# A change to a kernel

A Trainium2 kernel in raw Bass. Each change is traced through the code before it is run; then its result is given, and at the end why.

## The inputs

The reference program's inputs, by name, type and shape:

~~~text
x: float32 [16, 128, 128]
ctx_1024: float32 [16, 128, 128]
L0_xattn_igate_w: float32 [8, 384]
L0_xattn_igate_b: float32 [8]
L0_xattn_fgate_w: float32 [8, 384]
L0_xattn_fgate_b: float32 [8]
L0_xattn_ln_scale: float32 [128]
L0_ffn_k0: bool [256, 512]
L0_ffn_k1: bool [512, 512]
L0_ffn_k2: bool [512, 128]
L0_ffn_s0: float32 []
L0_ffn_s1: float32 []
L0_ffn_s2: float32 []
~~~

## The kernel

This version passes the check below.

~~~python
from contextlib import ExitStack
import concourse.bass as bass
from concourse import mybir
F32 = mybir.dt.float32
F16 = mybir.dt.float16
U8 = mybir.dt.uint8
ALU = mybir.AluOpType
ACT = mybir.ActivationFunctionType
B, S, D = 16, 128, 128
NH = 8
DH = D // NH
GB = 4
NG = B // GB
FG = 2
NF = B // FG
FFN_LAG = 5
SLOTS = B + FFN_LAG + 2
F = 512
FT = F // 128
FU = 2
FB = 3
LAST = 2 * FT // FU
VW = 32
ONE = DH
TOK = FG * S
XR = 3 * GB
LN_EPS = 1e-5
EPS = 1e-6
LOWEST = -3.0e38
DIRECT = 2
NEVER = 1e30
QK_SCALE = 1.0 / DH ** 0.5
X2_SCALE = 2.0 ** 12
W0_SCALE = 2.0 ** -4
W1_SCALE = 2.0 ** -9
OUT_SCALE = 8.0 / (X2_SCALE * W0_SCALE * W1_SCALE)
def ffn_of_slot(n):
    f, r = divmod(n - FFN_LAG, FG)
    early, late = (([(f - 1, 3)], [(f, 0), (f, 1)]), ([(f - 1, LAST)], [(f, 2)]))[r]
    return tuple([(i, m) for i, m in part if 0 <= i < NF] for part in (early, late))
SUMS = [at for n in range(SLOTS) for part in ffn_of_slot(n) for at in part]
HIDDEN_SUMS = [at for at in SUMS if at[1] < LAST]
def sums_to(f, m):
    return SUMS.index((f, m)) + 1
def hidden_to(f, m):
    return HIDDEN_SUMS.index((f, m)) + 1
def xattn_ffn(nc, x, ctx_in, igate_w, igate_b, fgate_w, fgate_b, ln_scale, k0, k1, k2, s0, s1, s2, running_max, out):
    with ExitStack() as stack:
        def sb(name, shape, dt=F32):
            return stack.enter_context(nc.sbuf_tensor(name, shape, dt))
        def ps(name, shape, dt=F32):
            return stack.enter_context(nc.psum_tensor(name, shape, dt))
        def sem(name):
            return stack.enter_context(nc.semaphore(name))
        ident = sb("ident", [128, 128])
        ident16 = sb("ident16", [128, 128], F16)
        gate_rows = sb("gate_rows", [2 * NH, 3 * D])
        wq = sb("wq", [128, 2, VW])
        wkv = sb("wkv", [128, 2, VW])
        bias_in = sb("bias_in", [NH, 2])
        gate_b = sb("gate_b", [128, 2])
        lns = sb("lns", [128, D])
        above = sb("above", [128, S])
        minus_half = sb("minus_half", [128, 1])
        s_in = sb("s_in", [128, 3])
        s_work = sb("s_work", [128, 8])
        k0_in = sb("k0_in", [128, 2, F], U8)
        k1_in = sb("k1_in", [128, FT, F], U8)
        k2_in = sb("k2_in", [128, FT, D], U8)
        w0 = sb("w0", [128, F], F16)
        w1 = sb("w1", [128, FT, F], F16)
        w2 = sb("w2", [128, FT, D], F16)
        xs = sb("xs", [128, B, D])
        cs_in = sb("cs_in", [128, B, D])
        vals = sb("vals", [128, 2, GB, NH, VW])
        xn = sb("xn", [128, 2 * GB, D])
        st_q = sb("st_q", [128, GB, 6])
        mv_q = sb("mv_q", [128, GB, 2])
        ve_q = sb("ve_q", [128, GB])
        rs_q = sb("rs_q", [128, GB])
        qcT = sb("qcT", [128, 2, GB, 2, S])
        q_heads = sb("q_heads", [128, 2, GB, NH, S])
        f_min = sb("f_min", [128, S])
        f_abs = sb("f_abs", [128, S])
        f_exp = sb("f_exp", [128, S])
        f_ln = sb("f_ln", [128, S])
        cumf = sb("cumf", [128, S])
        a_row = sb("a_row", [128, S])
        max_row = sb("max_row", [128, 2, S])
        m_row = sb("m_row", [128, S])
        aT = sb("aT", [128, 2, GB, VW])
        em = sb("em", [128, 2, GB, VW])
        maxb = sb("maxb", [128, 2, GB, NH, S])
        dmat = sb("dmat", [128, 2, NH, S])
        cmat = sb("cmat", [128, 2, NH, S])
        oT = sb("oT", [128, 2, 2, S])
        den = sb("den", [128, 2, NH])
        hatt = sb("hatt", [128, 2, D])
        st_h = sb("st_h", [128, 2, 6])
        mv_h = sb("mv_h", [128, 2, 2])
        ve_h = sb("ve_h", [128, 2])
        rs_h = sb("rs_h", [128, 2])
        hsc = sb("hsc", [128, 2, D])
        x1 = sb("x1", [128, XR, D])
        st_x = sb("st_x", [128, 2, 6])
        mv_x = sb("mv_x", [128, 2, 2])
        ve_x = sb("ve_x", [128, 2])
        rs_x = sb("rs_x", [128, 2])
        x2 = sb("x2", [128, 2, D])
        x2p = sb("x2p", [128, 2, 2, D], F16)
        x2T = sb("x2T", [128, 2, 2, TOK], F16)
        h1 = sb("h1", [128, FT, 2, TOK], F16)
        h2 = sb("h2", [128, FT, 2, TOK], F16)
        outb = sb("outb", [128, 2, FG, D])
        pG = ps("pG", [128, 4, S])
        pS = ps("pS", [128, NH, S])
        pO = ps("pO", [128, 4, S])
        pX = ps("pX", [128, 2, 2, TOK], F16)
        pF = [ps(f"pF{i}", [128, 2, TOK], F32) for i in range(FB)]
        ctx_loaded = [sem(f"ctx_loaded{g}") for g in range(NG)]
        x_loaded = [sem(f"x_loaded{g}") for g in range(NG)]
        gatew_loaded = sem("gatew_loaded")
        ffnw_loaded = sem("ffnw_loaded")
        lns_loaded = sem("lns_loaded")
        consts_ready = sem("consts_ready")
        q_heads_cleared = sem("q_heads_cleared")
        cleared = sem("cleared")
        gatew_turned = sem("gatew_turned")
        gatew_ready = sem("gatew_ready")
        ffnw_ready = sem("ffnw_ready")
        q_stats = sem("q_stats")
        q_rstd = sem("q_rstd")
        xn_ready = sem("xn_ready")
        vals_ready = sem("vals_ready")
        turned = sem("turned")
        turned_out = sem("turned_out")
        gates_ready = sem("gates_ready")
        f_min_ready = sem("f_min_ready")
        f_ln_ready = sem("f_ln_ready")
        max_ready = sem("max_ready")
        m_ready = sem("m_ready")
        am_turned = sem("am_turned")
        am_ready = sem("am_ready")
        max_stored = sem("max_stored")
        max_spread = [[sem(f"max_spread{p}{j}") for j in range(GB)] for p in range(2)]
        heads_spread = [sem(f"heads_spread{p}") for p in range(2)]
        scores_ready = sem("scores_ready")
        exp_ready = sem("exp_ready")
        direct_spread = sem("direct_spread")
        direct_masked = sem("direct_masked")
        masked = sem("masked")
        c_ready = sem("c_ready")
        pv_ready = sem("pv_ready")
        oT_ready = sem("oT_ready")
        o_turned = sem("o_turned")
        o_read = sem("o_read")
        h_stats = sem("h_stats")
        h_centre = sem("h_centre")
        h_rstd = sem("h_rstd")
        x_stats = sem("x_stats")
        x_rstd = sem("x_rstd")
        x1_ready = sem("x1_ready")
        x2_ready = sem("x2_ready")
        x2_high = sem("x2_high")
        x2_low = sem("x2_low")
        x2_turned = sem("x2_turned")
        x2T_ready = sem("x2T_ready")
        ffn_sums = sem("ffn_sums")
        ffn_high = sem("ffn_high")
        ffn_low = sem("ffn_low")
        out_ready = sem("out_ready")
        out_stored = [sem(f"out_stored{p}") for p in range(2)]
        dve_own = sem("dve_own")
        act_own = sem("act_own")
        pool_own = sem("pool_own")
        def group_rows(dram, g):
            return dram[GB * g:GB * (g + 1)].rearrange("b s d -> s b d")
        def ffn_place(f, m):
            return pF[SUMS.index((f, m)) % FB][:, :]
        def hidden(f, m, part):
            tile = FU * m % FT
            return (h1 if m < LAST // 2 else h2)[:, tile:tile + FU, part]
        def store(sp, f):
            sp.wait_ge(out_ready, f + 1)
            sp.dma_start(out[FG * f:FG * (f + 1)].rearrange("b s d -> s b d"),
                         outb[:, f % 2]).then_inc(out_stored[f % 2], 16)
        block = stack.enter_context(nc.Block())
        @block.sync
        def _(sp):
            def load_x(g):
                sp.dma_start(xs[:, GB * g:GB * (g + 1)], group_rows(x, g)).then_inc(x_loaded[g], 16)
            def load_ctx(g):
                sp.dma_start(cs_in[:, GB * g:GB * (g + 1)], group_rows(ctx_in, g)).then_inc(ctx_loaded[g], 16)
            load_x(0)
            for n, bias in enumerate((igate_b, fgate_b)):
                sp.dma_start(bias_in[:, n:n + 1], bias.rearrange("(h a) -> h a", a=1)).then_inc(gatew_loaded, 16)
            load_x(1)
            load_ctx(1)
            for k_dram, k_in in ((k0, k0_in), (k1, k1_in), (k2, k2_in)):
                sp.dma_start(k_in[:, :, :], k_dram.rearrange("(c p) n -> p c n", p=128)).then_inc(ffnw_loaded, 16)
            load_x(2)
            def spread_heads(g):
                sp.wait_ge(q_heads_cleared, g % 2 + 1)
                if g >= 2:
                    sp.wait_ge(scores_ready, 2 * GB * (g - 1))
                sp.wait_ge(turned_out, 2 * (g + 1))
                for h in range(NH):
                    sp.dma_start(q_heads[DH * h:DH * (h + 1), g % 2, :, h],
                                  qcT[DH * h:DH * (h + 1), g % 2, :, 0]).then_inc(heads_spread[g % 2], 16)
            for g in range(NG):
                spread_heads(g)
                p = g % 2
                sp.wait_ge(max_ready, g + 1)
                sp.dma_start(running_max[g], max_row[:, p, :]).then_inc(max_stored, 16)
                sp.wait_ge(max_stored, 16 * (g + 1))
                if g >= 2:
                    sp.wait_ge(exp_ready, GB * (g - 1))
                for j in range(DIRECT if g == 0 else 0, GB):
                    sp.dma_start(maxb[:, p, j],
                                 running_max[g:g + 1, 32 * j:32 * j + NH].broadcast_to([128, NH, S])).then_inc(max_spread[p][j], 16)
                if g == 0:
                    load_ctx(2)
                    load_x(3)
                    load_ctx(3)
            for f in range(NF):
                store(sp, f)
            for p in range(2):
                sp.wait_ge(out_stored[p], 16 * (NF // 2))
        @block.tensor
        def _(pe):
            def turn(g, part):
                if part == 1:
                    pe.wait_ge(ctx_loaded[g], 16)
                    if g >= 1:
                        pe.wait_ge(am_ready, g)
                else:
                    pe.wait_ge(xn_ready, GB * (g + 1))
                    pe.wait_ge(turned_out, 2 * g + 1)
                for n in range(GB * g, GB * (g + 1)):
                    last = pe.transpose(pG[:, n % GB], cs_in[:, n] if part == 1 else xn[:, n % (2 * GB)], ident[:, :])
                last.then_inc(turned, 1)
            def gates(g):
                if g == 0:
                    pe.wait_ge(gatew_ready, 1)
                pe.wait_ge(turned_out, 2 * (g + 1))
                for n in range(2):
                    for part, w in enumerate((wq, wkv)):
                        for j in range(GB):
                            last = pe.matmul(pG[32 * j:32 * j + VW, n], w[:, n, :], qcT[:, g % 2, j, part],
                                             start=(part == 0), stop=(part == 1))
                last.then_inc(gates_ready, 1)
            def turn_am(g):
                pe.wait_ge(m_ready, g + 1)
                pe.transpose(pG[:, 2], a_row[:, :], ident[:, :])
                pe.transpose(pG[:, 3], m_row[:, :], ident[:, :]).then_inc(am_turned, 1)
            def spread_max(n):
                pe.wait_ge(max_ready, 1)
                if n >= 1:
                    pe.wait_ge(direct_masked, n)
                for h in range(NH):
                    last = pe.matmul(pF[h // 4][:, h % 4 // 2, S * (h % 2):S * (h % 2 + 1)],
                                     ident[:, 32 * n + h:32 * n + h + 1].broadcast_to([128, 128]),
                                     max_row[:, 0], start=True, stop=True)
                last.then_inc(direct_spread, 1)
            def scores(n):
                g, j = divmod(n, GB)
                if j == 0:
                    pe.wait_ge(heads_spread[g % 2], 16 * NH * (g // 2 + 1))
                for half in range(2):
                    if n >= 1:
                        pe.wait_ge(c_ready, 2 * (n - 1) + half + 1)
                    pe.matmul(pS[:, 4 * half:4 * half + 4].rearrange("p h s -> p (h s)"), qcT[:, g % 2, j, 1],
                              q_heads[:, g % 2, j, 4 * half:4 * half + 4].rearrange("p h s -> p (h s)"),
                              start=True, stop=True).then_inc(scores_ready, 1)
            def weigh(n):
                pe.wait_ge(vals_ready, n + 1)
                if n >= 1:
                    pe.wait_ge(o_read, n)
                for half in range(2):
                    pe.wait_ge(c_ready, 2 * n + half + 1)
                    for i in range(4):
                        h = 4 * half + i
                        last = pe.matmul(pO[32 * i:32 * i + VW, half], vals[:, n // GB % 2, n % GB, h],
                                         cmat[:, n % 2, h], start=True, stop=True)
                last.then_inc(pv_ready, 1)
            def turn_o(n):
                pe.wait_ge(oT_ready, n + 1)
                for half in range(2):
                    last = pe.transpose(pO[:, 2 + half], oT[:, n % 2, half], ident[:, :])
                last.then_inc(o_turned, 1)
            def turn_x2(n):
                f, j = divmod(n, FG)
                if j == 0 and f >= 2:
                    pe.wait_ge(x2T_ready, f - 1)
                pe.wait_ge(x2_high, n + 1)
                pe.wait_ge(x2_low, n + 1)
                for part in range(2):
                    last = pe.transpose(pX[:, f % 2, part, S * j:S * (j + 1)], x2p[:, n % 2, part], ident16[:, :])
                last.then_inc(x2_turned, 1)
            def ffn(f, m):
                at = SUMS.index((f, m))
                if at >= FB:
                    f_before, m_before = SUMS[at - FB]
                    if m_before == LAST:
                        pe.wait_ge(out_ready, f_before + 1)
                    else:
                        pe.wait_ge(ffn_low, hidden_to(f_before, m_before))
                bank = ffn_place(f, m)
                if m == LAST:
                    pe.wait_ge(ffn_low, hidden_to(f, LAST - 1))
                    for j in range(FG):
                        for k in range(FT):
                            for part in range(2):
                                last = pe.matmul(bank[:, 0, D * j:D * (j + 1)], h2[:, k, part, S * j:S * (j + 1)],
                                                 w2[:, k], start=(k == 0 and part == 0),
                                                 stop=(k == FT - 1 and part == 1))
                    last.then_inc(ffn_sums, 1)
                    return
                for u in range(FU):
                    tile = (FU * m + u) % FT
                    columns = slice(128 * tile, 128 * (tile + 1))
                    if m < LAST // 2:
                        if m == 0:
                            pe.wait_ge(ffnw_ready, 1)
                            pe.wait_ge(x2T_ready, f + 1)
                        for part in range(2):
                            last = pe.matmul(bank[:, u], w0[:, columns], x2T[:, f % 2, part],
                                             start=(part == 0), stop=(part == 1))
                    else:
                        pe.wait_ge(ffn_low, hidden_to(f, LAST // 2 - 1))
                        for k in range(FT):
                            for part in range(2):
                                last = pe.matmul(bank[:, u], w1[:, k, columns], h1[:, k, part],
                                                 start=(k == 0 and part == 0), stop=(k == FT - 1 and part == 1))
                last.then_inc(ffn_sums, 1)
            pe.wait_ge(consts_ready, 1)
            pe.wait_ge(gatew_loaded, 16 * 4)
            for part in range(3):
                last = pe.transpose(pF[0][0:D, 0, 2 * NH * part:2 * NH * (part + 1)], gate_rows[:, D * part:D * (part + 1)],
                                    ident[0:2 * NH, 0:2 * NH])
            for j in range(GB):
                last = pe.matmul(pF[0][32 * j:32 * j + VW, 0, 6 * NH:6 * NH + 2], ident[0:NH, 0:VW], bias_in[:, :], start=True, stop=True)
            last.then_inc(gatew_turned, 1)
            turn(0, 1)
            turn(0, 0)
            gates(0)
            spread_max(0)
            turn_am(0)
            turn(1, 1)
            for n in range(1, DIRECT):
                spread_max(n)
            turn(1, 0)
            for n in range(SLOTS):
                g, k = divmod(n, GB)
                prepare = n < B and g + 1 < NG
                early, late = ffn_of_slot(n)
                if prepare and k == 0 and n > 0:
                    gates(g + 1)
                if n < B:
                    scores(n)
                if n == 0:
                    gates(1)
                if prepare and k == 1:
                    turn_am(g + 1)
                if k == 3 and g + 2 < NG:
                    turn(g + 2, 1)
                if 0 <= n - 1 < B:
                    weigh(n - 1)
                if 0 <= n - 4 < B:
                    turn_x2(n - 4)
                if k == 3 and g + 2 < NG:
                    turn(g + 2, 0)
                for f, m in early:
                    ffn(f, m)
                if 0 <= n - 1 < B:
                    turn_o(n - 1)
                for f, m in late:
                    ffn(f, m)
        @block.scalar
        def _(act):
            own = [0]
            def step(ins):
                own[0] += 1
                ins.then_inc(act_own, 1)
                act.wait_ge(act_own, own[0])
            def turn_out(g, part):
                act.wait_ge(turned, 2 * g + 2 - part)
                if part == 1 and g >= 2:
                    act.wait_ge(scores_ready, 2 * GB * (g - 1))
                act.copy(qcT[:, g % 2, :, part], pG[:, :]).then_inc(turned_out, 1)
            def gate_logs(g):
                act.wait_ge(f_min_ready, g + 1)
                step(act.activation(f_abs[:, :], pG[:, 1], ACT.Abs, bias=gate_b[:, 1:2]))
                step(act.activation(f_exp[:, :], f_abs[:, :], ACT.Exp, scale=-1.0))
                act.activation(f_ln[:, :], f_exp[:, :], ACT.Ln, bias=1.0).then_inc(f_ln_ready, 1)
            def gate_out(g):
                act.wait_ge(am_turned, g + 1)
                if g >= 2:
                    act.wait_ge(o_read, GB * (g - 1))
                act.copy(aT[:, g % 2].rearrange("p j h -> p (j h)"), pG[:, 2])
                e = em[:, g % 2].rearrange("p j h -> p (j h)")
                step(act.activation(e, pG[:, 3], ACT.Exp, scale=-1.0))
                act.activation(e, e, ACT.Copy, bias=EPS).then_inc(am_ready, 1)
            def decay(n, heads):
                if n >= B:
                    return
                g, j = divmod(n, GB)
                if heads[0] == 0:
                    act.wait_ge(am_ready, g + 1)
                    if n < DIRECT:
                        act.wait_ge(direct_masked, n + 1)
                    else:
                        act.wait_ge(masked, n - DIRECT + 1)
                    if n >= 2:
                        act.wait_ge(c_ready, 2 * (n - 1))
                for h in heads:
                    last = act.activation(dmat[:, n % 2, h], maxb[:, g % 2, j, h], ACT.Exp,
                                          bias=aT[:, g % 2, j, h:h + 1], scale=-1.0)
                if heads[-1] == NH - 1:
                    last.then_inc(exp_ready, 1)
            def take_o(n):
                act.wait_ge(pv_ready, n + 1)
                if n >= 2:
                    act.wait_ge(o_turned, n - 1)
                act.copy(oT[:, n % 2], pO[:, 0:2]).then_inc(oT_ready, 1)
            def x2_take_high(n):
                act.wait_ge(x2_ready, n + 1)
                if n >= 2:
                    act.wait_ge(x2_turned, n - 1)
                act.copy(x2p[:, n % 2, 0], x2[:, n % 2]).then_inc(x2_high, 1)
            def high(f, m):
                if m == LAST:
                    return
                act.wait_ge(ffn_sums, sums_to(f, m))
                act.activation(hidden(f, m, 0), ffn_place(f, m), ACT.Relu).then_inc(ffn_high, 1)
            act.preload_act_table_set("natural_log_exp_and_others")
            act.dma_start(cs_in[:, 0:GB], group_rows(ctx_in, 0)).then_inc(ctx_loaded[0], 16)
            act.dma_start(gate_rows[0:NH, :], igate_w).then_inc(gatew_loaded, 16)
            act.dma_start(gate_rows[NH:2 * NH, :], fgate_w).then_inc(gatew_loaded, 16)
            act.dma_start(lns[:, :], ln_scale.rearrange("(a d) -> a d", a=1).broadcast_to([128, D])).then_inc(lns_loaded, 16)
            for i, s in enumerate((s0, s1, s2)):
                act.dma_start(s_in[:, i:i + 1], s.rearrange("(a d) -> a d", a=1).broadcast_to([128, 1])).then_inc(ffnw_loaded, 16)
            act.wait_ge(consts_ready, 1)
            turn_out(0, 1)
            turn_out(0, 0)
            gate_logs(0)
            gate_out(0)
            turn_out(1, 1)
            turn_out(1, 0)
            decay(0, range(NH))
            for n in range(SLOTS):
                g, k = divmod(n, GB)
                prepare = n < B and g + 1 < NG
                for f, m in ffn_of_slot(n - 1)[1]:
                    high(f, m)
                if prepare and k == 0:
                    gate_logs(g + 1)
                if prepare and k == 1:
                    gate_out(g + 1)
                decay(n + 1, range(0, 3))
                if k == 3 and g + 2 < NG:
                    turn_out(g + 2, 1)
                if 0 <= n - 1 < B:
                    take_o(n - 1)
                if k == 3 and g + 2 < NG:
                    turn_out(g + 2, 0)
                for f, m in ffn_of_slot(n)[0]:
                    high(f, m)
                if 0 <= n - 3 < B:
                    x2_take_high(n - 3)
                decay(n + 1, range(3, NH))
        @block.vector
        def _(dve):
            own = [0]
            def mark(ins):
                own[0] += 1
                ins.then_inc(dve_own, 1)
                return own[0]
            def step(ins):
                dve.wait_ge(dve_own, mark(ins))
            def q_statistics(n):
                if n >= B:
                    return None
                if n % GB == 0:
                    dve.wait_ge(x_loaded[n // GB], 16)
                return mark(dve.bn_stats(st_q[:, n % GB], xs[:, n]))
            def q_moments(n, stats):
                if n >= B:
                    return
                dve.wait_ge(dve_own, stats)
                if n >= GB:
                    dve.wait_ge(q_rstd, n - GB + 1)
                dve.bn_aggr(mv_q[:, n % GB], st_q[:, n % GB]).then_inc(q_stats, 1)
            def norm_q(n):
                if n >= B:
                    return
                dve.wait_ge(q_rstd, n + 1)
                dve.wait_ge(q_stats, n + 1)
                if n >= 2 * GB and n % GB == 0:
                    dve.wait_ge(turned, 2 * (n // GB - 1))
                dve.tensor_scalar(xn[:, n % (2 * GB)], xs[:, n], mv_q[:, n % GB, 0:1], rs_q[:, n % GB:n % GB + 1],
                                  ALU.subtract, ALU.mult).then_inc(xn_ready, 1)
            def forget_min(g):
                dve.wait_ge(gates_ready, g + 1)
                dve.tensor_scalar(f_min[:, :], pG[:, 1], gate_b[:, 1:2], 0.0, ALU.add, ALU.min).then_inc(f_min_ready, 1)
            def gate_scans(g):
                dve.wait_ge(f_ln_ready, g + 1)
                dve.wait_ge(f_min_ready, g + 1)
                step(dve.tensor_tensor_scan(cumf[:, :], f_min[:, :], f_ln[:, :], 0.0, ALU.add, ALU.subtract))
                if g >= 1:
                    dve.wait_ge(am_turned, g)
                step(dve.scalar_tensor_tensor(out=a_row[:, :], in0=pG[:, 0], scalar=gate_b[:, 0:1], in1=cumf[:, :],
                                              op0=ALU.add, op1=ALU.subtract))
                if g >= 2:
                    dve.wait_ge(max_stored, 16 * (g - 1))
                dve.tensor_tensor_scan(max_row[:, g % 2], a_row[:, :], a_row[:, :], LOWEST,
                                       ALU.max, ALU.max).then_inc(max_ready, 1)
                dve.wait_ge(max_ready, g + 1)
                dve.tensor_tensor(m_row[:, :], cumf[:, :], max_row[:, g % 2], ALU.add).then_inc(m_ready, 1)
            def direct_mask(n):
                dve.wait_ge(direct_spread, n + 1)
                if n == 0:
                    dve.wait_ge(consts_ready, 1)
                for half in range(2):
                    last = dve.tensor_tensor(maxb[:, 0, n, 4 * half:4 * half + 4],
                                             pF[half][:, :].rearrange("p a (h s) -> p (a h) s", s=S),
                                             above[:, :].unsqueeze(1).broadcast_to([128, 4, S]), ALU.max)
                last.then_inc(direct_masked, 1)
            def make_c(n):
                dve.wait_ge(exp_ready, n + 1)
                if n >= 2:
                    dve.wait_ge(pv_ready, n - 1)
                for half in range(2):
                    part = slice(4 * half, 4 * half + 4)
                    dve.wait_ge(scores_ready, 2 * n + half + 1)
                    dve.scalar_tensor_tensor(out=cmat[:, n % 2, part].rearrange("p h s -> p (h s)"),
                                             in0=pS[:, part].rearrange("p h s -> p (h s)"), scalar=QK_SCALE,
                                             in1=dmat[:, n % 2, part].rearrange("p h s -> p (h s)"),
                                             op0=ALU.mult, op1=ALU.mult).then_inc(c_ready, 1)
            def by_head(n):
                return pO[:, 2:4].rearrange("p a (i v) -> p (a i) v", v=VW)
            def normalizer_1(n):
                dve.wait_ge(o_turned, n + 1)
                dve.wait_ge(am_ready, n // GB + 1)
                return mark(dve.scalar_tensor_tensor(out=den[:, n % 2], in0=by_head(n)[:, :, ONE], scalar=EPS,
                                                     in1=em[:, n // GB % 2, n % GB, 0:NH],
                                                     op0=ALU.subtract, op1=ALU.max, reverse0=True))
            def normalizer_2(n, before):
                dve.wait_ge(dve_own, before)
                return mark(dve.scalar_tensor_tensor(out=den[:, n % 2], in0=by_head(n)[:, :, ONE], scalar=EPS,
                                                     in1=den[:, n % 2], op0=ALU.add, op1=ALU.max))
            def normalizer_3(n, before):
                dve.wait_ge(dve_own, before)
                return mark(dve.reciprocal(den[:, n % 2], den[:, n % 2]))
            def head_out(n, before):
                dve.wait_ge(dve_own, before)
                dve.tensor_tensor(hatt[:, n % 2].rearrange("p (h d) -> p h d", d=DH), by_head(n)[:, :, 0:DH],
                                  den[:, n % 2].unsqueeze(2).broadcast_to([128, NH, DH]), ALU.mult).then_inc(o_read, 1)
            def h_statistics(n):
                dve.wait_ge(o_read, n + 1)
                return mark(dve.bn_stats(st_h[:, n % 2], hatt[:, n % 2]))
            def h_moments(n, before):
                dve.wait_ge(dve_own, before)
                dve.bn_aggr(mv_h[:, n % 2], st_h[:, n % 2]).then_inc(h_stats, 1)
            def h_centred(n):
                if n == 0:
                    dve.wait_ge(lns_loaded, 16)
                dve.wait_ge(h_stats, n + 1)
                dve.scalar_tensor_tensor(out=hsc[:, n % 2], in0=hatt[:, n % 2], scalar=mv_h[:, n % 2, 0:1],
                                         in1=lns[:, :], op0=ALU.subtract, op1=ALU.mult).then_inc(h_centre, 1)
            def residual(n):
                if n >= XR and n % FG == 0:
                    dve.wait_ge(out_ready, (n - XR) // FG + 1)
                dve.wait_ge(h_centre, n + 1)
                dve.wait_ge(h_rstd, n + 1)
                dve.scalar_tensor_tensor(out=x1[:, n % XR], in0=hsc[:, n % 2], scalar=rs_h[:, n % 2:n % 2 + 1],
                                         in1=xs[:, n], op0=ALU.mult, op1=ALU.add).then_inc(x1_ready, 1)
            def x_statistics(n):
                dve.wait_ge(x1_ready, n + 1)
                return mark(dve.bn_stats(st_x[:, n % 2], x1[:, n % XR]))
            def x_moments(n, before):
                dve.wait_ge(dve_own, before)
                dve.bn_aggr(mv_x[:, n % 2], st_x[:, n % 2]).then_inc(x_stats, 1)
            def norm_x(n):
                e = n % 2
                dve.wait_ge(x_rstd, n + 1)
                dve.wait_ge(x_stats, n + 1)
                if n >= 2:
                    dve.wait_ge(x2_low, n - 1)
                dve.tensor_scalar(x2[:, e], x1[:, n % XR], mv_x[:, e, 0:1], rs_x[:, e:e + 1],
                                  ALU.subtract, ALU.mult).then_inc(x2_ready, 1)
            def take_x2T(f):
                dve.wait_ge(x2_turned, FG * (f + 1))
                if f >= 2:
                    dve.wait_ge(ffn_sums, sums_to(f - 2, LAST // 2 - 1))
                dve.tensor_copy(x2T[:, f % 2], pX[:, f % 2]).then_inc(x2T_ready, 1)
            def low(f, m):
                if m == LAST:
                    dve.wait_ge(ffn_sums, sums_to(f, m))
                    if f >= 2:
                        dve.wait_ge(out_stored[f % 2], 16 * (f // 2))
                    dve.scalar_tensor_tensor(out=outb[:, f % 2].rearrange("p j d -> p (j d)"), in0=ffn_place(f, m)[:, 0],
                                             scalar=s_work[:, 7:8],
                                             in1=x1[:, FG * f % XR:FG * f % XR + FG].rearrange("p j d -> p (j d)"),
                                             op0=ALU.mult, op1=ALU.add).then_inc(out_ready, 1)
                    return
                dve.wait_ge(ffn_high, hidden_to(f, m))
                dve.scalar_tensor_tensor(out=hidden(f, m, 1), in0=ffn_place(f, m), scalar=0.0, in1=hidden(f, m, 0),
                                         op0=ALU.max, op1=ALU.subtract).then_inc(ffn_low, 1)
            def ffn_weights():
                dve.wait_ge(ffnw_loaded, 16 * 6)
                step(dve.tensor_scalar(s_work[:, 0:2], s_in[:, 0:2], 0.0, 2.0, ALU.is_ge, ALU.mult))
                step(dve.tensor_scalar(s_work[:, 0:2], s_work[:, 0:2], 1.0, None, ALU.subtract))
                step(dve.tensor_tensor(s_work[:, 2:4], s_work[:, 0:2], s_in[:, 0:2], ALU.mult))
                step(dve.tensor_scalar(s_work[:, 4:5], s_work[:, 0:1], W0_SCALE, None, ALU.mult))
                step(dve.tensor_scalar(s_work[:, 5:6], s_work[:, 1:2], 2.0 * W1_SCALE, None, ALU.mult))
                step(dve.tensor_scalar(s_work[:, 6:7], s_work[:, 1:2], W1_SCALE, None, ALU.mult))
                step(dve.tensor_tensor(s_work[:, 7:8], s_work[:, 2:3], s_work[:, 3:4], ALU.mult))
                step(dve.tensor_tensor(s_work[:, 7:8], s_work[:, 7:8], s_in[:, 2:3], ALU.mult))
                step(dve.tensor_scalar(s_work[:, 7:8], s_work[:, 7:8], OUT_SCALE, None, ALU.mult))
                step(dve.tensor_tensor(w0[:, :], k0_in[:, 0], k0_in[:, 1], ALU.subtract))
                step(dve.tensor_scalar(w0[:, :], w0[:, :], s_work[:, 4:5], None, ALU.mult))
                step(dve.tensor_scalar(w1[:, :, :], k1_in[:, :, :], s_work[:, 5:6], s_work[:, 6:7],
                                       ALU.mult, ALU.subtract))
                dve.tensor_scalar(w2[:, :, :], k2_in[:, :, :], 2.0, 1.0, ALU.mult, ALU.subtract).then_inc(ffnw_ready, 1)
            def gate_cols(part):
                return pF[0][0:D, 0, 2 * NH * part:2 * NH * (part + 1)].rearrange("p (n h) -> p n h", n=2)
            step(dve.memset(wq[:, :, :], 0.0))
            dve.memset(wkv[:, :, :], 0.0).then_inc(cleared, 1)
            dve.wait_ge(cleared, 1)
            def q_group(g):
                at = q_statistics(GB * g)
                for n in range(GB * g, GB * (g + 1)):
                    after = q_statistics(n + 1) if n + 1 < GB * (g + 1) else None
                    q_moments(n, at)
                    at = after
            def norm_group(g):
                for n in range(GB * g, GB * (g + 1)):
                    norm_q(n)
            q_group(0)
            norm_group(0)
            dve.wait_ge(gatew_turned, 1)
            step(dve.tensor_copy(gate_b[:, :], pF[0][:, 0, 6 * NH:6 * NH + 2]))
            step(dve.tensor_copy(wq[:, :, 0:NH], gate_cols(0)))
            step(dve.tensor_copy(wkv[:, :, 0:NH], gate_cols(1)))
            dve.tensor_tensor(wkv[:, :, 0:NH], gate_cols(2), wkv[:, :, 0:NH], ALU.add).then_inc(gatew_ready, 1)
            q_group(1)
            forget_min(0)
            norm_group(1)
            gate_scans(0)
            for n in range(DIRECT):
                direct_mask(n)
            ffn_weights()
            for n in range(2 * GB, 2 * GB + 2):
                q_moments(n, q_statistics(n))
            norm_q(2 * GB)
            for n in range(SLOTS):
                g, k = divmod(n, GB)
                prepare = n < B and g + 1 < NG
                before = ffn_of_slot(n - 1)[1]
                early, late = ffn_of_slot(n)
                behind = 0 <= n - 1 < B
                for f, m in before:
                    low(f, m)
                if prepare and k == 0:
                    forget_min(g + 1)
                if n < B:
                    make_c(n)
                if 0 <= n - 3 < B:
                    norm_x(n - 3)
                if 0 <= n - 2 < B:
                    residual(n - 2)
                q_at = q_statistics(n + 2 * GB + 2)
                if 0 <= n - 2 < B:
                    x_at = x_statistics(n - 2)
                if prepare and k == 0:
                    gate_scans(g + 1)
                if (n - FFN_LAG) % FG == 0 and 0 <= n - FFN_LAG < B:
                    take_x2T((n - FFN_LAG) // FG)
                for f, m in early:
                    low(f, m)
                if behind:
                    at = normalizer_1(n - 1)
                norm_q(n + 2 * GB + 1)
                if behind:
                    at = normalizer_2(n - 1, at)
                q_moments(n + 2 * GB + 2, q_at)
                if 0 <= n - 2 < B:
                    x_moments(n - 2, x_at)
                if behind:
                    at = normalizer_3(n - 1, at)
                    head_out(n - 1, at)
                if behind:
                    at = h_statistics(n - 1)
                if behind:
                    h_moments(n - 1, at)
                if behind:
                    h_centred(n - 1)
        @block.gpsimd
        def _(pool):
            own = [0]
            def step(ins):
                own[0] += 1
                ins.then_inc(pool_own, 1)
                pool.wait_ge(pool_own, own[0])
            def rstd(dst, var, work, scale):
                step(pool.tensor_scalar(work, var, LN_EPS, scale, ALU.add, ALU.mult))
                return pool.tensor_tensor(dst, work, minus_half[:, :], ALU.pow)
            def q_scale(n, count=1):
                if n >= B:
                    return
                e = n % GB
                pool.wait_ge(q_stats, n + count)
                if n >= GB:
                    pool.wait_ge(xn_ready, n + count - GB)
                step(pool.tensor_scalar(ve_q[:, e:e + count], mv_q[:, e:e + count, 1], LN_EPS, None, ALU.add))
                pool.tensor_tensor(rs_q[:, e:e + count], ve_q[:, e:e + count],
                                   minus_half[:, :].broadcast_to([128, count]), ALU.pow).then_inc(q_rstd, count)
            def take_values(n):
                if n >= B:
                    return
                g, j = divmod(n, GB)
                if j == 0:
                    pool.wait_ge(ctx_loaded[g], 16)
                if n >= 2 * GB:
                    pool.wait_ge(pv_ready, n - 2 * GB + 1)
                pool.tensor_copy(vals[:, g % 2, j, :, 0:DH], cs_in[:, n].rearrange("p (h d) -> p h d", d=DH)).then_inc(vals_ready, 1)
            def mask(n):
                if n >= B:
                    return
                g, j = divmod(n, GB)
                direct = g % 2 == 0 and j < DIRECT
                pool.wait_ge(max_spread[g % 2][j], 16 * (g // 2 + (0 if direct else 1)))
                pool.affine_select(out=maxb[:, g % 2, j], in_=maxb[:, g % 2, j], compare_op=ALU.is_ge, fill=NEVER,
                                   base=0, pattern=[[0, NH], [1, S]], channel_multiplier=-1).then_inc(masked, 1)
            def h_scale(n):
                e = n % 2
                pool.wait_ge(h_stats, n + 1)
                if n >= 2:
                    pool.wait_ge(x1_ready, n - 1)
                rstd(rs_h[:, e:e + 1], mv_h[:, e, 1:2], ve_h[:, e:e + 1], 1.0).then_inc(h_rstd, 1)
            def x_scale(n):
                e = n % 2
                pool.wait_ge(x_stats, n + 1)
                if n >= 2:
                    pool.wait_ge(x2_ready, n - 1)
                rstd(rs_x[:, e:e + 1], mv_x[:, e, 1:2], ve_x[:, e:e + 1], X2_SCALE ** -2).then_inc(x_rstd, 1)
            def x2_take_low(n):
                pool.wait_ge(x2_high, n + 1)
                pool.tensor_tensor(x2p[:, n % 2, 1], x2[:, n % 2], x2p[:, n % 2, 0], ALU.subtract).then_inc(x2_low, 1)
            step(pool.memset(minus_half[:, :], -0.5))
            step(pool.memset(ident[:, :], 0.0))
            step(pool.affine_select(out=ident[:, :], in_=ident[:, :], compare_op=ALU.not_equal, fill=1.0, base=0,
                                    pattern=[[-1, 128]], channel_multiplier=1))
            step(pool.tensor_copy(ident16[:, :], ident[:, :]))
            step(pool.memset(above[:, :], NEVER))
            step(pool.affine_select(out=above[:, :], in_=above[:, :], compare_op=ALU.is_gt, fill=LOWEST,
                                    base=0, pattern=[[-1, S]], channel_multiplier=1))
            step(pool.memset(vals[:, :, :, :, DH:VW], 0.0))
            pool.memset(vals[:, :, :, :, ONE:ONE + 1], 1.0).then_inc(consts_ready, 1)
            pool.wait_ge(consts_ready, 1)
            q_scale(0, GB)
            pool.memset(q_heads[:, 0], 0.0).then_inc(q_heads_cleared, 1)
            q_scale(GB, GB)
            pool.memset(q_heads[:, 1], 0.0).then_inc(q_heads_cleared, 1)
            for n in range(GB):
                take_values(n)
            q_scale(2 * GB)
            q_scale(2 * GB + 1)
            for n in range(SLOTS):
                if n % GB != 2:
                    mask(n + 2)
                if 0 <= n - 3 < B:
                    x2_take_low(n - 3)
                if n % GB == 2:
                    mask(n + 2)
                q_scale(n + 2 * GB + 2)
                if 0 <= n - 2 < B:
                    x_scale(n - 2)
                take_values(n + GB)
                if 0 <= n - 1 < B:
                    h_scale(n - 1)
_INS = ['x', 'ctx_1024', 'L0_xattn_igate_w', 'L0_xattn_igate_b', 'L0_xattn_fgate_w', 'L0_xattn_fgate_b',
        'L0_xattn_ln_scale', 'L0_ffn_k0', 'L0_ffn_k1', 'L0_ffn_k2', 'L0_ffn_s0', 'L0_ffn_s1', 'L0_ffn_s2']
def kernel(**inputs):
    import numpy as np
    import concourse.bacc as bacc
    from concourse.bass_utils import run_bass_kernel_spmd
    nc = bacc.Bacc("TRN2", target_bir_lowering=False, num_devices=1)
    arrays, args = {}, []
    for name in _INS:
        a = np.ascontiguousarray(inputs[name])
        arrays[f"in_{name}"] = a
        args.append(nc.dram_tensor(f"in_{name}", a.shape, mybir.dt.from_np(a.dtype), kind="ExternalInput").ap())
    running_max = nc.dram_tensor("running_max", [NG, 128, S], F32, kind="Internal").ap()
    out = nc.dram_tensor("out", [B, S, D], F32, kind="ExternalOutput").ap()
    xattn_ffn(nc, *args, running_max, out)
    result = run_bass_kernel_spmd(nc, [arrays], core_ids=[0])
    return result.results[0]["out"]
~~~

## The check

Each version is built for the chip and then run in the instruction-level simulator with its race detector on. The run must end, and the outputs must be finite and agree with the reference within bounds. A version can fail by a data race, a semaphore race, a deadlock, NaN or inf, wrong values, a read of memory that it has not written, or a refusal by the build. The simulator fills memory that was never written with NaN and refuses most reads of bytes that still belong to an earlier tile.

## Change 1, to the kernel above

~~~diff
--- before.py
+++ after.py
@@ -27,7 +27,7 @@
 LN_EPS = 1e-5
 EPS = 1e-6
 LOWEST = -3.0e38
-DIRECT = 2
+DIRECT = 1
 NEVER = 1e30
 QK_SCALE = 1.0 / DH ** 0.5
 X2_SCALE = 2.0 ** 12
@@ -122,6 +122,7 @@
         gatew_loaded = sem("gatew_loaded")
         ffnw_loaded = sem("ffnw_loaded")
         lns_loaded = sem("lns_loaded")
+        ident_ready = sem("ident_ready")
         consts_ready = sem("consts_ready")
         q_heads_cleared = sem("q_heads_cleared")
         cleared = sem("cleared")
@@ -333,6 +334,11 @@
                                 last = pe.matmul(bank[:, u], w1[:, k, columns], h1[:, k, part],
                                                  start=(k == 0 and part == 0), stop=(k == FT - 1 and part == 1))
                 last.then_inc(ffn_sums, 1)
+            def keep_busy(products):
+                for _ in range(products):
+                    pe.matmul(pS[:, 0], ident[:, :], ident[:, :], start=True, stop=True)
+            pe.wait_ge(ident_ready, 1)
+            keep_busy(14)
             pe.wait_ge(consts_ready, 1)
             pe.wait_ge(gatew_loaded, 16 * 4)
             for part in range(3):
@@ -342,14 +348,20 @@
                 last = pe.matmul(pF[0][32 * j:32 * j + VW, 0, 6 * NH:6 * NH + 2], ident[0:NH, 0:VW], bias_in[:, :], start=True, stop=True)
             last.then_inc(gatew_turned, 1)
             turn(0, 1)
+            keep_busy(4)
             turn(0, 0)
+            keep_busy(3)
             gates(0)
+            keep_busy(12)
             spread_max(0)
             turn_am(0)
+            keep_busy(8)
             turn(1, 1)
             for n in range(1, DIRECT):
                 spread_max(n)
+            keep_busy(8)
             turn(1, 0)
+            keep_busy(10)
             for n in range(SLOTS):
                 g, k = divmod(n, GB)
                 prepare = n < B and g + 1 < NG
@@ -607,7 +619,7 @@
                 dve.wait_ge(ffn_high, hidden_to(f, m))
                 dve.scalar_tensor_tensor(out=hidden(f, m, 1), in0=ffn_place(f, m), scalar=0.0, in1=hidden(f, m, 0),
                                          op0=ALU.max, op1=ALU.subtract).then_inc(ffn_low, 1)
-            def ffn_weights():
+            def ffn_scalars():
                 dve.wait_ge(ffnw_loaded, 16 * 6)
                 step(dve.tensor_scalar(s_work[:, 0:2], s_in[:, 0:2], 0.0, 2.0, ALU.is_ge, ALU.mult))
                 step(dve.tensor_scalar(s_work[:, 0:2], s_work[:, 0:2], 1.0, None, ALU.subtract))
@@ -618,8 +630,10 @@
                 step(dve.tensor_tensor(s_work[:, 7:8], s_work[:, 2:3], s_work[:, 3:4], ALU.mult))
                 step(dve.tensor_tensor(s_work[:, 7:8], s_work[:, 7:8], s_in[:, 2:3], ALU.mult))
                 step(dve.tensor_scalar(s_work[:, 7:8], s_work[:, 7:8], OUT_SCALE, None, ALU.mult))
+            def ffn_weights_0():
                 step(dve.tensor_tensor(w0[:, :], k0_in[:, 0], k0_in[:, 1], ALU.subtract))
                 step(dve.tensor_scalar(w0[:, :], w0[:, :], s_work[:, 4:5], None, ALU.mult))
+            def ffn_weights_1():
                 step(dve.tensor_scalar(w1[:, :, :], k1_in[:, :, :], s_work[:, 5:6], s_work[:, 6:7],
                                        ALU.mult, ALU.subtract))
                 dve.tensor_scalar(w2[:, :, :], k2_in[:, :, :], 2.0, 1.0, ALU.mult, ALU.subtract).then_inc(ffnw_ready, 1)
@@ -648,11 +662,11 @@
             forget_min(0)
             norm_group(1)
             gate_scans(0)
+            for n in range(2 * GB, 2 * GB + 2):
+                q_moments(n, q_statistics(n))
             for n in range(DIRECT):
                 direct_mask(n)
-            ffn_weights()
-            for n in range(2 * GB, 2 * GB + 2):
-                q_moments(n, q_statistics(n))
+            ffn_scalars()
             norm_q(2 * GB)
             for n in range(SLOTS):
                 g, k = divmod(n, GB)
@@ -662,10 +676,12 @@
                 behind = 0 <= n - 1 < B
                 for f, m in before:
                     low(f, m)
-                if prepare and k == 0:
+                if prepare and k == 0 and n > 0:
                     forget_min(g + 1)
                 if n < B:
                     make_c(n)
+                if n == 0:
+                    forget_min(1)
                 if 0 <= n - 3 < B:
                     norm_x(n - 3)
                 if 0 <= n - 2 < B:
@@ -696,6 +712,10 @@
                     h_moments(n - 1, at)
                 if behind:
                     h_centred(n - 1)
+                if n == 0:
+                    ffn_weights_0()
+                if n == 1:
+                    ffn_weights_1()
         @block.gpsimd
         def _(pool):
             own = [0]
@@ -750,8 +770,9 @@
                 pool.tensor_tensor(x2p[:, n % 2, 1], x2[:, n % 2], x2p[:, n % 2, 0], ALU.subtract).then_inc(x2_low, 1)
             step(pool.memset(minus_half[:, :], -0.5))
             step(pool.memset(ident[:, :], 0.0))
-            step(pool.affine_select(out=ident[:, :], in_=ident[:, :], compare_op=ALU.not_equal, fill=1.0, base=0,
-                                    pattern=[[-1, 128]], channel_multiplier=1))
+            pool.affine_select(out=ident[:, :], in_=ident[:, :], compare_op=ALU.not_equal, fill=1.0, base=0,
+                               pattern=[[-1, 128]], channel_multiplier=1).then_inc(ident_ready, 1)
+            pool.wait_ge(ident_ready, 1)
             step(pool.tensor_copy(ident16[:, :], ident[:, :]))
             step(pool.memset(above[:, :], NEVER))
             step(pool.affine_select(out=above[:, :], in_=above[:, :], compare_op=ALU.is_gt, fill=LOWEST,
~~~

### Trace

1. The diff, hunk by hunk.
 - `DIRECT = 1`: touches the range of `spread_max`, `direct_mask` and the SP spread DMAs, the waits in `decay`, and `direct` in `mask`. Semaphores `direct_spread`, `direct_masked`, `masked`, `max_spread[0][1]`; buffer `maxb[:, 0, 1]`.
 - New semaphore `ident_ready`.
 - PE gains `keep_busy`, writing `pS[:, 0]` from `ident`, after a wait on `ident_ready`, and six further calls in the prologue.
 - `ffn_weights` splits into `ffn_scalars`, `ffn_weights_0`, `ffn_weights_1`: `s_work`, `w0`, `w1`, `w2`, `ffnw_ready`.
 - The q moments of 8 and 9 move ahead of `direct_mask`.
 - `forget_min(1)` moves behind `make_c(0)`.
 - `ffn_weights_0/1` run at the ends of DVE slots 0 and 1.
 - Pool's `affine_select` on `ident` increments `ident_ready` instead of `pool_own`.

2. `DIRECT`, direct side. PE runs `spread_max(0)`; `for n in range(1, DIRECT)` is empty. `direct_spread` ends at 1. DVE runs `direct_mask(0)` only, waiting for 1, so `direct_masked` ends at 1. `decay(0)` waits `direct_masked >= 1`. This side balances, and `maxb[:, 0, 0]` has one writer before its read.

3. `DIRECT`, DMA side. For g = 0 SP now runs `for j in range(DIRECT if g == 0 else 0, GB)` over j = 1, 2, 3. The writer of `maxb[:, 0, 1]` is therefore a DMA ending in `max_spread[0][1]` = 16. In `mask`, sample 1 would have g = 0, j = 1, `direct` false, and a wait for 16. Sample 9 has g = 2, j = 1 and waits for 32; two DMAs give 32. The formula is right, provided that `mask(1)` is called.

4. Is `mask(1)` called? Pool's prologue has `take_values` and `q_scale` calls and no `mask`. The slot loop calls `mask(n + 2)` once per slot, either before or after `x2_take_low`. Slot 0 gives `mask(2)`, slot 1 `mask(3)`, slot 2 `mask(4)`, slot 13 `mask(15)`; from slot 14 the function returns on `n >= B`. The first sample masked is 2. No call has argument 1, and the diff leaves this loop alone. With the earlier constant 2, samples 0 and 1 were both direct, which matched the offset `n + 2`.

5. What orders ACT's read for sample 1? In ACT slot 0, `decay(1, range(0, 3))` takes the branch `n < DIRECT` as false and waits `masked >= 1 - 1 + 1 = 1`. The increment that meets it is that of `mask(2)`, which waited on `max_spread[0][2] >= 16`. ACT then reads `maxb[:, 0, 1, h]`. The writer is the DMA for j = 1, whose only completion signal is `max_spread[0][1]`. The other waits before that read are `consts_ready >= 1`, `am_ready >= 1`, `direct_masked >= 1` by `decay(0)`, the `turned` ones of `turn_out` and the gate chain; none follows from that DMA.

6. Could the j = 2 DMA stand in for the j = 1 DMA, since SP issues j = 1 first? The Trainium skill's page "DMA: Bandwidth & Descriptors" says that completion is not FIFO per issuing engine, and that a kernel author's ordering is the completion semaphore of the DMA itself. Its finer statement that a semaphore write is strongly ordered within one SDMA engine is a property of descriptors; the same page still tells the author to wait for the DMA's own semaphore. The first wait on `max_spread[0][1]` anywhere is `mask(9)`, far later. The DMA write and the ACT read of the same SBUF bytes are thus unordered by any wait in the code. This is a data race on every schedule, in the sense of missing order, even if the bytes happen to be there.

7. Further consequences. If the bytes have landed, sample 1 is used without its causal mask: `affine_select` never puts `NEVER` there, so `dmat` holds weights for future positions and output batch 1 would be wrong. The count also runs short: `masked` totals 14 (samples 2 to 15), each `decay(n)` waits for n, and `decay(15)` in ACT slot 14 waits for 15. ACT would stop there, and `make_c(15)` with it. For samples 2 to 14 the wait is met by `mask(n + 1)`, which follows `mask(n)`, so those reads are covered, only late. Checking that for a cycle: `decay(4)` needs `mask(5)`, whose `max_spread[1][1]` comes from SP's g = 1 round and does not need exp 4. `decay(7)` needs `mask(8)`; the g = 2 spreads wait `exp_ready >= 4`, available. `decay(11)` needs `mask(12)`, whose g = 3 DMA waits `exp_ready >= 8`, available. The certain stop is at 15.

8. Also `max_spread[0][1]`: the g = 2 DMA may be issued once `exp_ready >= 4`, with no wait ever made on the first 16. That leaves the two increments unordered, a further weakness, but at a later point than step 5.

9. `keep_busy`. `ident` is read after `ident_ready >= 1`, which the final `affine_select` posts on completion. PSUM: pG 1 bank, pS 2, pO 1, pX 1, pF 3 make 8; `pS[:, 0]` lies in the first pS bank. Does anyone else touch it in the prologue? `make_c(0)` is pS's first reader and waits `scores_ready >= 1`, posted by a matmul after every `keep_busy`; matmuls complete in program order. The 128 fp32 columns fit one bank and `start=True` overwrites. Closed.

10. Pool's hunk. `own` counts only `step` calls, so `pool_own` stays in line, and `pool.wait_ge(ident_ready, 1)` stands before `ident16` reads `ident`. PE still waits `consts_ready` before using the remaining constants. Closed.

11. Weights. `ffn_scalars` steps every `s_work` write; `w0` is built in slot 0, `w1` and `w2` in slot 1. `ffnw_ready` comes from the `w2` instruction behind stepped ones. The first consumer is `ffn(0, 0)` in slot 5's late part, and PE reaches it with no DVE slot 0 or 1 instruction depending on it. `pF[0]` and `pF[1]` are free by then because `direct_mask(0)` precedes the stepped scalars.

12. `forget_min(1)` after `make_c(0)`. `make_c(0)` needs `exp_ready` 1 from `decay(0)`, issued before ACT's loop, and `scores(0)`, issued before `gates(1)`. ACT's `gate_logs(1)` then waits `f_min_ready` 2, which follows. No cycle. The moved q moments need `q_rstd >= 6`, and Pool's `q_scale(GB, GB)` raises it to 8 from `q_stats` 8 alone. Closed.

13. Weighing. The earliest fault is ACT's read of `maxb[:, 0, 1]` in slot 0 against the j = 1 spread DMA, with no ordering wait on any schedule. The hang at `decay(15)` is equally certain but many slots later; wrong values for sample 1 would need the run to finish. With the race detector on, the data race should be what is met first, with the hang as the alternative if the detector accepts the DMA order.

Verdict before the run: it fails with a data race (chance of passing: 2 in 100).

### Result

The version produced NaN or inf.

~~~text
NonfiniteError: dt.float32@maxb_set+1152:[[8192, 128], [1, 128]]_acted has 11 nonfinite elements, 0.067138671875%
~~~

## Trying a fix

Step 4 found it: no `mask(1)`. Offset 1152 is 1024 + 128, sample 1, head 1 of `maxb`. The 11 nonfinite elements of 16384 are likely `Exp` overflow at unmasked future positions. The prologue must mask samples `DIRECT` to 1, which also supplies the missing wait and count.

~~~diff
--- before.py
+++ after.py
@@ -789,4 +789,6 @@
             q_scale(2 * GB)
             q_scale(2 * GB + 1)
+            for n in range(DIRECT, 2):
+                mask(n)
             for n in range(SLOTS):
                 if n % GB != 2:
~~~

`mask(1)` waits for its own DMA, writes `NEVER` and posts the first `masked`, so `decay(n)` waiting for n is met by `mask(n)`, and the total becomes 15, which `decay(15)` needs. The new risk is a cycle in Pool's prologue. The wait needs only `max_ready` and the SP chain, and `q_scale` for 8 and 9 stands ahead of it, so DVE is not held. A fault hidden in the `keep_busy` or weight moves remains possible. Chance of passing: 92 in 100.

The patched version passed the check.

The pass confirms that masking sample 1 before the slot loop cures the fault; the patched version was not run on a chip. It does not test `keep_busy` or the weight moves alone, nor does it prove the overflow reading. Nothing of the change is given up. The forecast's "DVE is not held" is true of slot 0 only: slot 1's `norm_q(10)` needs `q_scale(10)`, behind `mask(1)`. The head of Pool's slot 0 would also do.

## Why change 1 failed

The deciding rule comes from the code: every sample that `direct_mask` does not cover needs its own `mask` call. At `DIRECT = 2` the prologue covered exactly the two samples that the offset in `mask(n + 2)` skips.

The size of the exponent comes from `gate_scans`: `a_row` is the input gate minus a running sum of log-sigmoids, so it climbs along the sequence. For a late key and an early query the exponent can likely pass about 88.7, where fp32 `Exp` overflows; an average climb of ln 2 gives about 88 over 127 steps.

A chip would be harmed too (not run): the code omits the causal mask there as well, and ACT would stop in slot 6, at `decay(7)`.

The trace in hindsight. Step 4 found the missing call, but steps 6, 7 and 13 ranked its effects wrongly. Step 12 said that `q_scale(GB, GB)` needs `q_stats` 8 alone; it also waits for `xn_ready >= 4`, which `norm_group(0)` has already supplied, so its conclusion stands.

Step 6 called the read a certain data race. It set aside the strongly ordered write, which by the DMA page lands after every earlier write of that SDMA engine. Both spreads come from SP, j = 1 first, and both have 128 as slowest dimension, so by that page's rule k = 16. The full count of the j = 2 DMA therefore covers j = 1's data. By the same rule it covers j = 1's own increments, so step 8 was wrong to call the first 16 and the g = 2 increments unordered: `exp_ready >= 4` already follows from `mask(2)`. That page still tells authors to wait on the first DMA's own semaphore. No race was reported before ACT reached head 1; the message does not say how the detector orders these DMAs.

Step 7 assumed that an unmasked sample gives finite weights, and step 13 that "wrong values for sample 1 would need the run to finish". Neither sized `scale=-1.0` with bias `aT` for a future key, which would have shown a possible overflow in ACT's slot 0, before any stop.

Step 7 also misplaced the stop. It is right that `masked` ends one short of what `decay(15)` needs, but its cycle check passed `decay(7)` by looking only at the spread DMA of `mask(8)`. In Pool slot 6 `x2_take_low(3)` stands before `mask(8)` and needs `x2_high >= 4`, which ACT posts only behind the wait of `decay(7)`, so by the code (not run) the stop comes there. In the patched version `decay(7)` is met by `mask(7)` from Pool slot 5, and both stops are gone.

To carry over. When a constant moves samples from one masking path to another, check that the loop with a fixed offset still visits each of them, and then size the exponent of the unmasked entries, since a missing causal mask can overflow before any wrong output or short semaphore count is met.
